# Patch embedding, gated long-convolution mixer, and top-2 mixture-of-experts feed-forward

A Trainium2 kernel in raw Bass, and a series of changes to it. Each change is traced through the code, then its result is given.

The kernel embeds image patches into ten token tiles, normalises them, and mixes them along the sequence with a long convolution whose first `PE_LAGS[i]` lags run on TensorE and whose remaining lags run on VectorE into `y[m]`. A softmax branch, shared by ScalarE and VectorE, scales that result before it is added to `v[m]`. A router then scores each token for eight experts; rows are scattered to expert tiles in DRAM, run through fp16 high/low split matmuls, and gathered back to be added into `h_tok`. The engines are ordered by named semaphores, and VectorE orders many of its own dependent instructions with the counter `dve_c`: `put` counts an instruction, `link` counts it and waits for everything counted so far, and `settle` only waits. The eight PSUM banks are shared in turn by embedding, convolution, gate and expert products.

## The inputs

The reference program's inputs, by name, type and shape:

~~~text
x: float32 [32, 3, 96, 96]
L0_tok_ln1_g: float32 [768]
L0_tok_ln1_b: float32 [768]
L0_tok_W: float32 [768, 192]
L0_tok_b: float32 [192]
L0_tok_ln2_g: float32 [192]
L0_tok_ln2_b: float32 [192]
L0_tok_cls_token: float32 [192]
L0_tok_pos_embed: float32 [1, 37, 192]
L0_attn_W_lin: float32 [576, 192]
L0_attn_b_lin: float32 [576]
L0_attn_conv_w: float32 [576, 1, 3]
L0_attn_conv_b: float32 [576]
L0_attn_W_out: float32 [192, 192]
L0_attn_b_out: float32 [192]
L0_attn_h_param: float32 [2, 192, 512]
L0_attn_win_b: float32 [1, 192, 1]
L0_attn_alphas: float32 [1, 192, 1]
L0_attn_Bmat: float32 [2, 1, 192, 1]
L0_ffn_input_ids: int32 [1, 512]
L0_ffn_gate_w: float32 [192, 8]
L0_ffn_gate_bias: float32 [8]
L0_ffn_w1: float32 [8, 192, 768]
L0_ffn_w2: float32 [8, 768, 192]
L0_ffn_w3: float32 [8, 192, 768]
L0_ffn_w1s: float32 [192, 768]
L0_ffn_w2s: float32 [768, 192]
L0_ffn_w3s: float32 [192, 768]
~~~

## The kernel

This version passes the check below. Parts that the changes do not touch are left out, as marked.

~~~python
from contextlib import ExitStack
import concourse.bass as bass
from concourse import mybir
ALU = mybir.AluOpType
ACT = mybir.ActivationFunctionType
F32 = mybir.dt.float32
F16 = mybir.dt.float16
I32 = mybir.dt.int32
AX = mybir.AxisListType
P = 128
B = 32
HB = 2
BH = B // HB
L = 37
LT = P // BH
TH = -(-L // LT)
LP = TH * LT
TILES = HB * TH
COLS = LP * BH
REAL = L * BH
PD = 768
FC = PD // P
D = 192
DT = D - P
ORDER = 2
PE_LAGS = (5, 10)
CB = REAL // 2
E = 8
I = 768
IC = I // P
EPS = 1e-5
LIMIT = 10.0
SILU_LIMIT = 9.999546021312975
SPLIT = COLS // 2
TOPK = 2
NX = E + 1
HI = I // 2
ROUTED = (TOPK * B * L + E * (P - 1)) // P
NT = TILES + ROUTED
GROUP = 8
GROUPS = (ROUTED - 2) // GROUP
assert TILES % 2 == 0 and ROUTED == GROUP * GROUPS + 2
ROW = 4 * P
XW = ROW // 2 + 1
SLOT = 6 * I + 2 * IC * D
W2_AT = 6 * I
CHUNKS = 3
CHUNK = 2 * I
RING = 3
KEPT = 7
TURNED = 4
C_BLIN, C_TAP, C_CONVB, C_ALPHA, C_WINB, C_BMAT = 0, 3, 12, 15, 16, 17
NCH = C_BMAT + ORDER
T_REAL, T_DOWN = 0, TILES
T_FULL, T_TILE = T_DOWN + TILES * E, T_DOWN + TILES * E + TILES
T_ID = T_TILE + ROUTED
T_PAD = T_ID + TILES
NTAB = T_PAD + ROUTED
def build(nc, xtok, pos, ident, steps, w_in, g1, b1, rows, cls, wlin_m, wlin_t, chan_m, chan_t,
          hp_m, hp_t, wout_m, wout_t, gate_m, gate_t, gate_b, tables, upper, w1, w3, w2, out):
    with ExitStack() as ctx:
        def sb(name, shape, dt=F32):
            return ctx.enter_context(nc.sbuf_tensor(name, shape, dt))
        def sem(name):
            return ctx.enter_context(nc.semaphore(name))
        ps = ctx.enter_context(nc.psum_tensor("ps", [P, 8, 512], F32))
        ps_tok = ps[:, 0:6, :].rearrange("p (a b) (h n) -> p a (b h) n", a=HB, h=2)
        ps_flat = ps[:, :, :].rearrange("p b n -> p (b n)")
        def psum16(bank, n):
            return ps[:, bank, 0:n // 2].bitcast(F16)
# ... lines 71 to 96 left out
        hp = [sb("hp_m_sb", [P, ORDER, L]), sb("hp_t_sb", [P, ORDER, L])]
        habs = [sb("habs_m", [P, ORDER, L]), sb("habs_t", [P, ORDER, L])]
        win = [sb("win_m", [P, L]), sb("win_t", [P, L])]
        hrec = sb("hrec", [P, ORDER, L])
        h0 = [sb("h0_m", [P, ORDER]), sb("h0_t", [P, ORDER])]
        step_sb = sb("step_sb", [P, L])
        gate = [sb("gate_m_sb", [P, E]), sb("gate_t_sb", [P, E])]
        gateb_sb = sb("gateb_sb", [P, E])
        stat = sb("stat", [P, TILES, 2, 6])
        mv = sb("mv", [P, TILES, 2])
        std = sb("std", [P, TILES])
        rstd = sb("rstd", [P, TILES])
        h_tok = sb("h_tok", [P, TILES, D])
# ... lines 110 to 129 left out
        LATE = 3
# ... lines 131 to 144 left out
        BLANK_IN = NX - LATE - 2
# ... lines 146 to 153 left out
        POS_AT = FC * (2 * D + P)
# ... lines 155 to 172 left out
        hhl = take(2, 2, HI, dtype=F16)
        hT = take(2, 2, 2 * HI, dtype=F16)
        ybuf = take(2, D)
        x_rows = nc.dram_tensor("x_rows", [ROUTED * P, XW], F32).ap()
        y_rows = nc.dram_tensor("y_rows", [(TOPK * TILES + ROUTED) * P, D], F32).ap()
        names = """s_small s_front s_out ones_set dve_c act_c pool_c wg_ready win_exp hw_ready habs_ready hsum_ready
            xf_turned xf_copied shift_ps shift_set wc_ready first_added cols_ready emb_ready emb_read var_ready std_ready utok_ready uT_ready u_ready zps_ready z_copied
            tap2_ready taps_done xT_ready exp_done rec_ready soft_ready sT_ready s_copied v_ready
            wout_ready o_ready gate_ps gexp gln gsq g1s g2s g3s pos_ready nmx_ready
            blank_set at_copied rows_cleared stats_done xhi_ready xlo_ready m_ready pre_ready pre_copied slots_ready place_ready s_scatter
            hi_split lo_split x_turned x_copied up_done silu_done clip_done h_ready hi_done lo_done h_turned ha_copied
            hb_copied down_done y_copied summed id16_set diag_ready v_base conv_ready s_turned h0_ready""".split()
        S = {n: sem(n) for n in names}
        (s_small, s_front, s_out, ones_set, dve_c, act_c, pool_c, wg_ready, win_exp, hw_ready, habs_ready, hsum_ready,
         xf_turned, xf_copied, shift_ps, shift_set, wc_ready, first_added, cols_ready, emb_ready, emb_read, var_ready, std_ready, utok_ready, uT_ready, u_ready, zps_ready, z_copied,
         tap2_ready, taps_done, xT_ready, exp_done, rec_ready, soft_ready, sT_ready, s_copied, v_ready,
         wout_ready, o_ready, gate_ps, gexp, gln, gsq, g1s, g2s, g3s, pos_ready, nmx_ready,
         blank_set, at_copied, rows_cleared, stats_done, xhi_ready, xlo_ready, m_ready, pre_ready, pre_copied, slots_ready, place_ready, s_scatter,
         hi_split, lo_split, x_turned, x_copied, up_done, silu_done, clip_done, h_ready, hi_done, lo_done, h_turned, ha_copied,
         hb_copied, down_done, y_copied, summed, id16_set, diag_ready, v_base, conv_ready, s_turned, h0_ready) = S.values()
        s_x = [sem(f"s_x{j}") for j in range(KEPT)]
# ... lines 194 to 204 left out
        NSMALL = 16 * len(small)
        NFRONT = 16 * len(later)
        N_DMAS = (3, 3, 1)
        EARLY = (NX - LATE) * CHUNKS
        def half(hb):
            return slice(64 * hb, 64 * hb + 64)
        def weights(e, q):
# ... lines 212 to 215 left out
        def loaded(eng, c):
            eng.wait_ge(s_w[c % RING], 16 * sum(N_DMAS[k % 3] for k in range(c + 1) if k % RING == c % RING))
        def at_least(eng, s, value):
            if not isinstance(value, int) or value > 0:
                eng.wait_ge(s, value)
        def load_chunk(eng, c):
# ... lines 222 to 226 left out
            if q < 2:
                eng.dma_start(stage[:, r, 0:I], src[e, 0:P, :]).then_inc(s_w[r], 16)
                for hb in range(HB):
                    eng.dma_start(stage[half(hb), r, I:2 * I], src[e, P:D, :]).then_inc(s_w[r], 16)
# ... lines 231 to 234 left out
        def _(sp):
            for dst, src in small:
                sp.dma_start(dst, src).then_inc(s_small, 16)
            for t in range(TILES):
                if t >= KEPT:
                    sp.wait_ge(stats_done, t - KEPT + 1)
                    sp.wait_ge(xf_turned, 2 * (t - KEPT + 1))
                sp.dma_start(xt[:, t % KEPT, :], xtok[t]).then_inc(s_x[t % KEPT], 16)
            for dst, src in later:
                sp.dma_start(dst, src).then_inc(s_front, 16)
            for c in range(RING):
                load_chunk(sp, c)
            for c in range(RING, NX * CHUNKS):
                load_chunk(sp, c)
                if c == RING:
                    sp.wait_ge(blank_set, 2)
                    sp.dma_start(x_rows.rearrange("(s p) n -> p s n", p=P), blank).then_inc(rows_cleared, 16)
            sp.wait_ge(s_scatter, 16 * TILES * TOPK)
            def load_x(s, par):
                sp.dma_start(xs_words[:, par, :], x_rows[bass.ts(s - TILES, P), :]).then_inc(s_xs[par], 16)
            def tiles(s0, n):
                for i in range(n):
                    sp.wait_ge(at_copied, s0 + i - TILES + 1)
                    load_x(s0 + i + 2, i % 2)
            load_x(TILES, 0)
            load_x(TILES + 1, 1)
            tiles(TILES, GROUP)
            with sp.Fori(1, GROUPS) as q:
                tiles(q * GROUP + TILES, GROUP)
            for par in range(2):
                sp.wait_ge(s_y[par], 8 * ROUTED)
            for t in range(TILES):
                n = min(LT, L - (t % TH) * LT) * BH
                sp.dma_start(gathered[0:n, t, :, :],
                             y_rows[0:TOPK * TILES * P, :].rearrange("(k t p) n -> p t k n", k=TOPK, t=TILES)[0:n, t, :, :]).then_inc(s_gather[t], 16)
            for hb in range(HB):
                for j in range(TH):
                    n = min(LT, L - j * LT)
                    sp.wait_ge(summed, hb * TH + j + 1)
                    sp.dma_start(out[hb * BH:(hb + 1) * BH, j * LT:j * LT + n, :].rearrange("b l e -> l b e"),
                                 h_tok[0:n * BH, hb * TH + j, :]).then_inc(s_out, 16)
            sp.wait_ge(s_out, 16 * TILES)
# ... lines 277 to 279 left out
            def link(ins):
                chain[0] += 1
                ins.then_inc(pool_c, 1)
                pool.wait_ge(pool_c, chain[0])
# ... lines 284 to 312 left out
            def scatter(k, t):
                n = min(LT, L - (t % TH) * LT) * BH
                pool.indirect_dma_start(x_rows, bass.IndirectOffsetOnAxis(slot_i[0:n, k, t:t + 1], 0),
                                        xr_words[0:n, t, :], None).then_inc(s_scatter, 16)
# ... lines 317 to 337 left out
            def store_y(i):
                pool.wait_ge(y_copied, TILES + i + 1)
                pool.wait_ge(at_copied, i + 1)
                pool.indirect_dma_start(y_rows, bass.IndirectOffsetOnAxis(y_at[:, i % 4, :], 0), ybuf[:, i % 2, :], None).then_inc(s_y[i % 2], 16)
# ... lines 342 to 348 left out
        def _(act):
            chain = [0]
            def link(ins):
                chain[0] += 1
                ins.then_inc(act_c, 1)
                act.wait_ge(act_c, chain[0])
# ... lines 355 to 358 left out
            def split_high(n):
                for c in range(done[0], done[0] + n):
                    e, q = divmod(c, CHUNKS)
                    r = c % RING
                    loaded(act, c)
                    if c == BLANK_IN * CHUNKS:
                        act.wait_ge(rows_cleared, 16)
                    w = weights(e, q)
                    if q < 2:
                        act.activation(w[:, 0:3:2, :], stage[:, r, :].rearrange("p (a n) -> p a n", a=2), ACT.Copy).then_inc(hi_split, 1)
                    else:
                        act.activation(w[:, 0, :], stage[:, r, 0:IC * D], ACT.Copy).then_inc(hi_split, 1)
                done[0] += n
# ... lines 372 to 374 left out
            def sqrt(n, halves=range(HB)):
                for hb in halves:
                    act.wait_ge(var_ready, 2 * n + hb + 1)
                    act.activation(std[:, hb * TH:(hb + 1) * TH], std[:, hb * TH:(hb + 1) * TH], ACT.Sqrt).then_inc(std_ready, 1)
# ... lines 379 to 400 left out
            def copy_uT(n, m, t):
                for hb in range(HB):
                    act.wait_ge(uT_ready, 2 * n + hb + 1)
                    act.activation(m[:, hb, :], ps_flat[:, hb * 2048:hb * 2048 + COLS], ACT.Copy).then_inc(u_ready, 1)
                    act.activation(t[half(hb), 0, :], ps_flat[half(hb), hb * 2048 + 1024:hb * 2048 + 1024 + COLS], ACT.Copy).then_inc(u_ready, 1)
            copy_uT(0, u[0], u[1])
            k = 0
            for n, (part, dst) in enumerate(((0, x[0]), (1, x[1]), (2, v))):
# ... lines 409 to 413 left out
                for m in range(2):
                    for hb in range(HB if m == 0 else 1):
                        for s in range(2):
                            act.wait_ge(zps_ready, k + 1)
                            act.activation(z[m][:, hb, s * SPLIT:(s + 1) * SPLIT], ps[:, 5 + k % 3, 0:SPLIT], ACT.Identity,
                                           bias=chan[m][:, C_BLIN + part:C_BLIN + part + 1]).then_inc(z_copied, 1)
                            k += 1
                act.wait_ge(z_copied, k)
                for m in range(2):
                    act.activation(dst[m][:, :, :], z[m][:, :, :], ACT.Identity, bias=chan[m][:, C_CONVB + part:C_CONVB + part + 1],
                                   scale=chan[m][:, C_TAP + 3 * part + 2:C_TAP + 3 * part + 3]).then_inc(tap2_ready, 1)
            def exps(i):
                act.wait_ge(nmx_ready, i + 1)
                for t in range(TILES):
                    act.activation(x_tok[i][:, t, :], ps_tok[:, t // TH, t % TH, 0:D], ACT.Exp, bias=mx[:, i, t:t + 1],
                                   accum_out=sums[:, i, t:t + 1]).then_inc(exp_done, 1)
            def scale_rows(i):
                act.wait_ge(rec_ready, i + 1)
                for t in range(TILES):
                    act.activation(x_tok[i][:, t, :], x_tok[i][:, t, :], ACT.Copy, scale=sums[:, i, t:t + 1]).then_inc(soft_ready, 1)
            def copy_back(i):
                for r in range(4):
                    act.wait_ge(s_turned, 4 * i + r + 1)
                    to = soft[i][0][:, r, :] if r < 2 else soft[i][1][half(r - 2), 0, :]
                    src = ps_flat[:, 3072:3072 + COLS] if r < 2 else ps_flat[half(r - 2), 3072:3072 + COLS]
                    act.activation(to, src, ACT.Copy).then_inc(s_copied, 1)
            exps(0)
            split_high(2)
            scale_rows(0)
            exps(1)
            copy_back(0)
            split_high(1)
            scale_rows(1)
            copy_back(1)
            split_high((NX - LATE) * CHUNKS - done[0] - 1)
            split_high(1)
            sqrt(3)
            for hb in range(HB):
                ts = slice(hb * TH, (hb + 1) * TH)
                act.wait_ge(utok_ready, TILES + (hb + 1) * TH)
                act.activation(xr[:, ts, 0:P], u_tok[:, ts, 0:P], ACT.Copy).then_inc(xhi_ready, 1)
                for r in range(2):
                    ins = act.activation(xr[:, ts, P + r * DT:P + (r + 1) * DT], u_tok[:, ts, P:D], ACT.Copy)
                    if r:
                        ins.then_inc(xhi_ready, 1)
            copy_uT(1, u[0], u[1])
            def silu(s, hh):
                k = 2 * s + hh
                act.wait_ge(up_done, k + 1)
                at_least(act, h_ready, k - 1)
                act.activation(sg[:, hh, :], ps[:, hh, 0:HI], ACT.Silu).then_inc(silu_done, 1)
            def high(s, hh):
                k = 2 * s + hh
# ... lines 467 to 469 left out
            def copy_x(s, par):
                act.wait_ge(x_turned, s + 1)
                at_least(act, up_done, 2 * s - 2)
                act.activation(xT[:, par, :, :].rearrange("p a n -> p (a n)"), psum16(6, ROW), ACT.Copy).then_inc(x_copied, 1)
            def copy_hb(s, par):
                act.wait_ge(h_turned, 2 * s + 2)
                at_least(act, down_done, s - 1)
                act.activation(hT[:, par, 1, :], psum16(5, 2 * HI), ACT.Copy).then_inc(hb_copied, 1)
            def tiles(s0, n, last=False):
                for i in range(n):
                    s, par = s0 + i, i % 2
                    silu(s, 0)
                    copy_hb(s - 1, 1 - par)
                    high(s, 0)
                    silu(s, 1)
                    if not (last and i == n - 1):
                        copy_x(s + 1, 1 - par)
                    high(s, 1)
# ... lines 488 to 511 left out
        def _(dve):
            chain = [0]
            def put(ins):
                chain[0] += 1
                ins.then_inc(dve_c, 1)
                return chain[0]
            def settle():
                dve.wait_ge(dve_c, chain[0])
            def link(ins):
                chain[0] += 1
                ins.then_inc(dve_c, 1)
                dve.wait_ge(dve_c, chain[0])
            def patch_stats(t):
                dve.wait_ge(s_x[t % KEPT], 16 * (t // KEPT + 1))
                for k in range(2):
                    put(dve.bn_stats(stat[:, t, k, :], xt[:, t % KEPT, k * PD // 2:(k + 1) * PD // 2]))
                settle()
                dve.bn_aggr(mv[:, t, :], stat[:, t, :, :]).then_inc(stats_done, 1)
            def variances(hb):
                ts = slice(hb * TH, (hb + 1) * TH)
                dve.wait_ge(stats_done, (hb + 1) * TH)
                settle()
                dve.tensor_scalar(std[:, ts], mv[:, ts, 1], EPS, None, ALU.add).then_inc(var_ready, 1)
            def norm_stats(src, hb):
                for t in range(hb * TH, (hb + 1) * TH):
                    put(dve.bn_stats(stat[:, t, 0, :], src[:, t, :]))
                settle()
                for t in range(hb * TH, (hb + 1) * TH):
                    put(dve.bn_aggr(mv[:, t, :], stat[:, t, 0:1, :]))
                variances(hb)
            def norm_scale(hb, n):
                t0 = hb * TH
                dve.wait_ge(std_ready, 2 * n + hb + 1)
                link(dve.reciprocal(rstd[:, t0:t0 + TH], std[:, t0:t0 + TH]))
            dve.wait_ge(s_small, NSMALL)
            dve.wait_ge(ones_set, 1)
            for c in range(FC):
                dve.tensor_scalar(wg_sb[:, c, :], w_sb[:, c, :], g1_sb[:, c:c + 1], None, ALU.mult).then_inc(wg_ready, 1)
                dve.tensor_scalar(b1_wide[:, c, :], ones[:, :], b1_sb[:, c:c + 1], None, ALU.mult).then_inc(wg_ready, 1)
            dve.wait_ge(win_exp, 2)
            for k in range(2):
                link(dve.tensor_scalar(win[k][:, :], win[k][:, :], chan[k][:, C_WINB:C_WINB + 1], None, ALU.add))
                dve.tensor_tensor(hp[k][:, :, :], hp[k][:, :, :], win[k][:, :].rearrange("p (a n) -> p a n", a=1).to_broadcast([P, ORDER, L]),
                                  ALU.mult).then_inc(hw_ready, 1)
            patch_stats(0)
            dve.wait_ge(cols_ready, 1)
            dve.scalar_tensor_tensor(out=wg_sb, in0=ps[:, 5, 0:D].rearrange("p (a n) -> p a n", a=1).to_broadcast([P, FC, D]),
                                     scalar=-1.0 / PD, in1=wg_sb, op0=ALU.mult, op1=ALU.add).then_inc(wc_ready, 1)
            for t in range(1, TH):
                patch_stats(t)
            variances(0)
            dve.wait_ge(hsum_ready, 1)
            link(dve.reciprocal(hrec[:, :, :], ps[:, 4, 256:256 + ORDER * L].rearrange("p (o l) -> p o l", o=ORDER)))
            dve.tensor_tensor(shift[:, :], ps[:, 4, 0:D], rows_sb[:, 0, :], ALU.add).then_inc(shift_set, 1)
            dve.wait_ge(shift_set, 1)
            for k in range(2):
                link(dve.tensor_tensor(hp[k][:, :, :], hp[k][:, :, :], hrec[:, :, :], ALU.mult))
                dve.tensor_tensor(h0[k][:, :], hp[k][:, :, 0], chan[k][:, C_BMAT:C_BMAT + ORDER], ALU.add).then_inc(h0_ready, 1)
            for t in range(TH, TILES):
                patch_stats(t)
            variances(1)
            for hb in range(HB):
# ... lines 574 to 576 left out
                for t in range(t0, t0 + TH):
                    dve.wait_ge(emb_ready, t0 + min((t - t0) // 2 * 2 + 2, TH))
                    dve.scalar_tensor_tensor(out=u_tok[:, t, :], in0=ps_tok[:, t // TH, t % TH, 0:D], scalar=rstd[:, t:t + 1],
                                             in1=shift[:, :], op0=ALU.mult, op1=ALU.add).then_inc(emb_read, 1)
                dve.wait_ge(emb_read, t0 + TH)
                norm_stats(u_tok, hb)
            for hb in range(HB):
                t0 = hb * TH
                ts = slice(t0, t0 + TH)
                norm_scale(hb, 1)
                for t in range(t0, t0 + TH):
                    put(dve.tensor_scalar(h_tok[:, t, :], u_tok[:, t, :], mv[:, t, 0:1], rstd[:, t:t + 1], ALU.subtract, ALU.mult))
                settle()
                link(dve.tensor_tensor(h_tok[:, ts, :], h_tok[:, ts, :], rows_sb[:, 1:2, :].to_broadcast([P, TH, D]), ALU.mult))
                dve.wait_ge(pos_ready, 1)
                link(dve.tensor_tensor(h_tok[:, ts, :], h_tok[:, ts, :], pos_sb[:, :, :], ALU.add))
                link(dve.tensor_copy(h_tok[0:BH, t0, :], cls_sb[:, :]))
                norm_stats(h_tok, hb)
            for hb in range(HB):
                t0 = hb * TH
                ts = slice(t0, t0 + TH)
                norm_scale(hb, 2)
                for t in range(t0, t0 + TH):
                    dve.tensor_scalar(u_tok[:, t, :], h_tok[:, t, :], mv[:, t, 0:1], rstd[:, t:t + 1], ALU.subtract, ALU.mult).then_inc(utok_ready, 1)
            dve.wait_ge(utok_ready, TILES)
            for hb in range(HB):
                ts = slice(hb * TH, (hb + 1) * TH)
                put(dve.tensor_tensor(h_tok[:, ts, :], h_tok[:, ts, :], rows_sb[:, 3:4, :].to_broadcast([P, TH, D]), ALU.add))
            settle()
            def row_max(i):
                dve.wait_ge(xT_ready, i + 1)
                link(dve.tensor_reduce(mx[:, i, :].rearrange("p (h t) -> p h t", h=HB), ps_tok[:, :, 0:TH, 0:D], AX.X, ALU.max))
                dve.tensor_scalar(mx[:, i, :], mx[:, i, :], -1.0, None, ALU.mult).then_inc(nmx_ready, 1)
            def row_scale(i):
                dve.wait_ge(exp_done, TILES * (i + 1))
                dve.reciprocal(sums[:, i, :], sums[:, i, :]).then_inc(rec_ready, 1)
            for n, (part, dst) in enumerate(((0, x[0]), (1, x[1]), (2, v))):
                dve.wait_ge(tap2_ready, 2 * n + 2)
                z = zs[n % 2]
                done = [0, 0]
                for back in (1, 2):
                    for m in range(2):
                        o = back * BH
                        tap = chan[m][:, C_TAP + 3 * part + 2 - back:C_TAP + 3 * part + 3 - back]
                        if back == 2:
                            dve.wait_ge(dve_c, done[m])
                        ins = dve.scalar_tensor_tensor(out=dst[m][:, :, o:], in0=z[m][:, :, 0:COLS - o], scalar=tap,
                                                       in1=dst[m][:, :, o:], op0=ALU.mult, op1=ALU.add)
                        if back == 1:
                            done[m] = put(ins)
                        else:
                            ins.then_inc(taps_done, 1)
                dve.wait_ge(taps_done, 2 * n + 2)
                if part == 1:
                    row_max(0)
                if part == 2:
                    for m in range(2):
                        dve.tensor_tensor(v[m][:, :, :], v[m][:, :, :], u[m][:, :, :], ALU.add).then_inc(v_base, 1)
            dve.wait_ge(v_base, 2)
            between = {PE_LAGS[0] + 4: lambda: row_scale(0), PE_LAGS[0] + 8: lambda: row_max(1),
                       PE_LAGS[0] + 13: lambda: row_scale(1)}
            for i in range(ORDER):
                first = PE_LAGS[i]
                done = [put(dve.memset(y[m][:, :, 0:first * BH], 0.0)) for m in range(2)]
                for j in range(first, L):
                    o = j * BH
                    if i == 0 and j in between:
                        between[j]()
                    for m in range(2):
                        dve.wait_ge(dve_c, done[m])
                        if j == first:
                            ins = dve.tensor_scalar(y[m][:, :, o:REAL], v[m][:, :, 0:REAL - o], hp[m][:, i, j:j + 1], None, ALU.mult)
                        else:
                            ins = dve.scalar_tensor_tensor(out=y[m][:, :, o:REAL], in0=v[m][:, :, 0:REAL - o], scalar=hp[m][:, i, j:j + 1],
                                                           in1=y[m][:, :, o:REAL], op0=ALU.mult, op1=ALU.add)
                        done[m] = put(ins)
                dve.wait_ge(conv_ready, i + 1)
                dve.wait_ge(s_copied, 4 * (i + 1))
                for m in range(2):
                    n = HB if m == 0 else 1
                    both = y[m][:, :, 0:REAL].rearrange("p h (b c) -> p h b c", b=2)
                    dve.wait_ge(dve_c, done[m])
                    done[m] = put(dve.tensor_tensor(both, both, ps[:, 4 * m:4 * m + 2 * n, 0:CB].rearrange("p (h b) c -> p h b c", h=n), ALU.add))
                for m in range(2):
                    dve.wait_ge(dve_c, done[m])
                    done[m] = put(dve.tensor_tensor(y[m][:, :, 0:REAL], y[m][:, :, 0:REAL], soft[i][m][:, :, 0:REAL], ALU.mult))
                for m in range(2):
                    dve.wait_ge(dve_c, done[m])
                    dve.tensor_tensor(v[m][:, :, 0:REAL], v[m][:, :, 0:REAL], y[m][:, :, 0:REAL], ALU.add).then_inc(v_ready, 1)
                dve.wait_ge(v_ready, 2 * (i + 1))
            for hb in range(HB):
                t0 = hb * TH
                ts = slice(t0, t0 + TH)
                dve.wait_ge(o_ready, (hb + 1) * TH)
                link(dve.tensor_tensor(h_tok[:, ts, :], h_tok[:, ts, :], ps_tok[:, hb, 0:TH, 0:D], ALU.add))
                norm_stats(h_tok, hb)
            for hb in range(HB):
                t0 = hb * TH
                norm_scale(hb, 3)
                for t in range(t0, t0 + TH):
                    dve.tensor_scalar(u_tok[:, t, :], h_tok[:, t, :], mv[:, t, 0:1], rstd[:, t:t + 1], ALU.subtract, ALU.mult).then_inc(utok_ready, 1)
            for hb in range(HB):
                ts = slice(hb * TH, (hb + 1) * TH)
                dve.wait_ge(xhi_ready, 2 * (hb + 1))
                dve.tensor_tensor(xr[:, ts, 2 * P:3 * P], u_tok[:, ts, 0:P], xr[:, ts, 0:P], ALU.subtract).then_inc(xlo_ready, 1)
                for r in range(2):
                    ins = dve.tensor_tensor(xr[:, ts, 3 * P + r * DT:3 * P + (r + 1) * DT], u_tok[:, ts, P:D],
                                            xr[:, ts, P:P + DT], ALU.subtract)
                    if r:
                        ins.then_inc(xlo_ready, 1)
            dve.wait_ge(gate_ps, 1)
            G = gs
            link(dve.tensor_copy(G[:, 6, :].rearrange("p (h n) -> p h n", h=HB), ps[:, 4:6, 0:TH * E]))
            link(dve.tensor_scalar(G[:, 7, :], G[:, 6, :], -1.0, None, ALU.mult))
            dve.tensor_tensor(G[:, 0, :], G[:, 6, :], G[:, 7, :], ALU.max).then_inc(g1s, 1)
            dve.wait_ge(gexp, 1)
            dve.tensor_scalar(G[:, 2, :], G[:, 1, :], 1.0, None, ALU.add).then_inc(g2s, 1)
            dve.wait_ge(g2s, 1)
            link(dve.tensor_scalar(G[:, 8, :], G[:, 2, :], 1.0, None, ALU.subtract))
# ... lines 696 to 703 left out
            def v3(k):
                return G[:, k, :].rearrange("p (t e) -> p t e", e=E)
            def over(k):
                return gr[:, k, :].rearrange("p (t a) -> p t a", a=1).to_broadcast([P, TILES, E])
# ... lines 708 to 723 left out
            def copy_counts():
                dve.wait_ge(pre_ready, 1)
                dve.tensor_copy(counts[:, :, :], ps[:, 7, 0:2 * TILES * E].rearrange("p (k n) -> p k n", k=2)).then_inc(pre_copied, 1)
                dve.wait_ge(pre_copied, 1)
            def sum_counts():
                link(dve.memset(run[:, 0, :], 0.0))
                for t in range(TILES):
                    link(dve.tensor_tensor(run[:, t + 1, :], run[:, t, :], counts[:, 1, t * E:(t + 1) * E], ALU.add))
# ... lines 732 to 764 left out
            def clip(s, hh):
                dve.wait_ge(up_done, 2 * s + hh + 1)
                dve.tensor_scalar(uc[:, hh, :], ps[:, 2 + hh, 0:HI], LIMIT, -LIMIT, ALU.min, ALU.max).then_inc(clip_done, 1)
# ... lines 768 to 774 left out
            def low(s, hh):
                k = 2 * s + hh
                dve.wait_ge(hi_done, k + 1)
                dve.tensor_tensor(hhl[:, hh, 1, :], hid[:, hh, :], hhl[:, hh, 0, :], ALU.subtract).then_inc(lo_done, 1)
            def copy_ha(s, par):
                dve.wait_ge(h_turned, 2 * s + 1)
                at_least(dve, down_done, s - 1)
                dve.tensor_copy(hT[:, par, 0, :], psum16(4, 2 * HI)).then_inc(ha_copied, 1)
            def add_y(s):
                dve.wait_ge(down_done, s + 1)
                dve.tensor_tensor(h_tok[:, s, :], h_tok[:, s, :], ps[:, 7, 0:D], ALU.add).then_inc(y_copied, 1)
            def copy_y(s, par, n_stored):
                dve.wait_ge(down_done, s + 1)
                at_least(dve, s_y[par], n_stored)
                dve.tensor_copy(ybuf[:, par, :], ps[:, 7, 0:D]).then_inc(y_copied, 1)
            def activate(s, hh):
                clip(s, hh)
                hidden(s, hh)
                low(s, hh)
            router = {(0, 0): lambda: largest(0), (0, 1): lambda: (largest(1), chosen()), (1, 0): lambda: (copy_counts(), sum_counts()),
                      (1, 1): lambda: (first_tiles(), token_slots()), (3, 1): tile_places, (4, 1): token_weights}
            for s in range(TILES):
                for hh in range(2):
# ... lines 798 to 802 left out
                    if (s, hh) in router:
                        router[s, hh]()
            def tiles(s0, n, stored=None):
                for i in range(n):
                    s, par = s0 + i, i % 2
                    activate(s, 0)
                    activate(s, 1)
                    if stored is None and i == 0:
                        add_y(s - 1)
                    else:
                        copy_y(s - 1, 1 - par, 16 * ((i - 1) // 2 + (0 if stored is None else stored)))
                    copy_ha(s, par)
            tiles(TILES, GROUP)
            with dve.Fori(1, GROUPS) as q:
                tiles(q * GROUP + TILES, GROUP, stored=q * (GROUP // 2))
            tiles(NT - 2, 2, stored=(ROUTED - 2) // 2)
            copy_y(NT - 1, 1, 16 * (ROUTED // 2 - 1))
            for t in range(TILES + 1):
                for k in range(TOPK):
                    a = t - k
                    if not 0 <= a < TILES:
                        continue
                    if k == 0:
                        dve.wait_ge(s_gather[a], 16)
                    else:
                        dve.wait_ge(first_added, a + 1)
                    n = min(LT, L - (a % TH) * LT) * BH
                    dve.scalar_tensor_tensor(out=h_tok[0:n, a, :], in0=gathered[0:n, a, k, :], scalar=wk[0:n, k, a:a + 1], in1=h_tok[0:n, a, :],
                                             op0=ALU.mult, op1=ALU.add).then_inc((first_added, summed)[k], 1)
        @block.tensor
        def _(pe):
            def mm(o, lhsT, rhs, first, last):
                return pe.matmul(o, lhsT, rhs, start=first, stop=last, skip_group_check=True)
            pe.wait_ge(s_small, NSMALL)
            pe.wait_ge(ones_set, 1)
            pe.wait_ge(wg_ready, 2 * FC)
            for c in range(FC):
                last = mm(ps[:, 5, 0:D], ones[:, :], wg_sb[:, c, :], c == 0, c == FC - 1)
            last.then_inc(cols_ready, 1)
            for c in range(FC):
                last = mm(ps[:, 4, 0:D], b1_wide[:, c, :], w_sb[:, c, :], c == 0, c == FC - 1)
            last.then_inc(shift_ps, 1)
            pe.wait_ge(habs_ready, 2)
            mm(ps[:, 4, 256:256 + ORDER * L], ones[:, :], habs[0][:, :, :].rearrange("p o l -> p (o l)"), True, False)
            mm(ps[:, 4, 256:256 + ORDER * L], ones[0:64, :], habs[1][0:64, :, :].rearrange("p o l -> p (o l)"), False, True).then_inc(hsum_ready, 1)
            def turn_patches(t):
                pe.wait_ge(s_x[t % KEPT], 16 * (t // KEPT + 1))
                for h in range(2):
                    at_least(pe, xf_copied, 2 * t + h - 1)
                    for i in range(FC // 2):
                        c = h * FC // 2 + i
                        last = pe.transpose(ps[:, 6 + h, i * P:(i + 1) * P], xt[:, t % KEPT, c * P:(c + 1) * P], id_sb[:, :])
                    last.then_inc(xf_turned, 1)
            def embed(t):
                pe.wait_ge(xf_copied, 2 * t + 2)
                for c in range(FC):
                    last = mm(ps_tok[:, t // TH, t % TH, 0:D], xf[:, t % TURNED, c, :], wg_sb[:, c, :], c == 0, c == FC - 1)
                last.then_inc(emb_ready, 1)
            turn_patches(0)
            pe.wait_ge(wc_ready, 1)
            for t in range(1, TILES):
                turn_patches(t)
                if t - 1 == TH:
                    pe.wait_ge(shift_set, 1)
                embed(t - 1)
            embed(TILES - 1)
            pe.wait_ge(emb_ready, TILES)
            def transpose_tail(hb, o, t, src=u_tok):
                if hb == 0:
                    return pe.transpose(ps_flat[0:DT, o:o + P], src[:, t, P:D], id_sb[:, :])
                return pe.transpose(ps_flat[:, o:o + P], src[:, t, D - P:D], id_sb[:, :])
            def transpose_u(n):
                for hb in range(HB):
                    for j in range(TH):
                        t = hb * TH + j
                        pe.wait_ge(utok_ready, n * TILES + t + 1)
                        o = hb * 2048 + j * P
                        pe.transpose(ps_flat[:, o:o + P], u_tok[:, t, 0:P], id_sb[:, :])
                        last = transpose_tail(hb, o + 1024, t)
                    last.then_inc(uT_ready, 1)
# ... lines 883 to 926 left out
            def long_conv(i):
                pe.wait_ge(diag_ready, 2 * sum(PE_LAGS[0:i + 1]))
                for a in range(3):
                    m, hb = divmod(a, HB)
# ... lines 931 to 939 left out
            pe.wait_ge(taps_done, 2)
            pe.wait_ge(z_copied, k)
            to_tokens(0)
            pe.wait_ge(taps_done, 4)
# ... lines 944 to 954 left out
            for t in range(TILES):
                hb, j = divmod(t, TH)
                cs = slice(j * P, (j + 1) * P)
                mm(ps_tok[:, t // TH, t % TH, 0:D], v[0][:, hb, cs], wout[0][:, :], True, False)
                mm(ps_tok[:, t // TH, t % TH, 0:D], v[1][half(hb), 0, cs], wout[1][half(hb), :], False, True).then_inc(o_ready, 1)
            pe.wait_ge(var_ready, 8)
            transpose_u(1)
            pe.wait_ge(u_ready, 8)
            for t in range(TILES):
                hb, j = divmod(t, TH)
                cs = slice(j * P, (j + 1) * P)
                mm(ps[:, 4 + hb, j * E:(j + 1) * E], u[0][:, hb, cs], gate[0][:, :], True, False)
                last = mm(ps[:, 4 + hb, j * E:(j + 1) * E], u[1][half(hb), 0, cs], gate[1][half(hb), :], False, True)
            last.then_inc(gate_ps, 1)
            def count():
                pe.wait_ge(m_ready, 1)
                n8 = TILES * E
                mm(ps[:, 7, 0:n8], upper_sb[:, :], gs[:, 12, :], True, True)
                mm(ps[:, 7, n8:2 * n8], ones[:, :], gs[:, 12, :], True, True).then_inc(pre_ready, 1)
            def turn_x(s, rows):
                at_least(pe, x_copied, s)
                for a in range(4):
                    last = pe.transpose(psum16(6, ROW)[:, a * P:(a + 1) * P], rows[:, a * P:(a + 1) * P], id16[:, :])
                last.then_inc(x_turned, 1)
            def up(s, par, hh, place):
                pe.wait_ge(x_copied, s + 1)
                at_least(pe, h_ready, 2 * s + hh - 1)
                for n in range(2):
                    for i, (a, b) in enumerate(((0, 0), (0, 1), (2, 0), (1, 2), (3, 2))):
                        at = place + (n * 3 * I + b * I + hh * HI)
                        last = mm(ps[:, 2 * n + hh, 0:HI], xT[:, par, a, :], w16[:, bass.ds(at, HI)], i == 0, i == 4)
                last.then_inc(up_done, 1)
            def turn_h(s, hh):
                k = 2 * s + hh
                pe.wait_ge(lo_done, k + 1)
                at_least(pe, (ha_copied, hb_copied)[hh], s)
                for a in range(2 * IC // 2):
                    last = pe.transpose(psum16(4 + hh, 2 * HI)[:, a * P:(a + 1) * P],
                                        hhl[:, hh, :, :].rearrange("p a n -> p (a n)")[:, a * P:(a + 1) * P], id16[:, :])
                last.then_inc(h_turned, 1)
            def down(s, par, place):
                pe.wait_ge(ha_copied, s + 1)
                pe.wait_ge(hb_copied, s + 1)
                at_least(pe, y_copied, s)
                for c in range(IC):
                    hh, i = divmod(c, IC // 2)
                    for a, b in ((0, 0), (0, 1), (1, 0)):
                        at = place + (W2_AT + b * IC * D + c * D)
                        last = mm(ps[:, 7, 0:D], hT[:, par, hh, a * HI + i * P:a * HI + (i + 1) * P], w16[:, bass.ds(at, D)],
                                  c == 0 and a == b == 0, c == IC - 1 and a == 1)
                last.then_inc(down_done, 1)
            def place_of(s):
                return pe.value_load(place_i[0:1, bass.ds(s - TILES, 1)], min_val=0, max_val=E * SLOT)
            def turn_loaded(s, par, n):
                pe.wait_ge(s_xs[par], n)
                turn_x(s, xs[:, par, :])
            def turn_shared(s):
                pe.wait_ge(xlo_ready, 2 * (s // TH + 1))
                turn_x(s, xr[:, s, :])
            pe.wait_ge(id16_set, 1)
            turn_shared(0)
            pe.wait_ge(lo_split, CHUNKS)
            for s in range(TILES):
                up(s, s % 2, 0, 0)
                if s > 0:
                    turn_h(s - 1, 1)
                if s == 1:
                    count()
# ... lines 1023 to 1029 left out
                        pe.wait_ge(pre_copied, 1)
                    down(s - 1, 1 - s % 2, 0)
                turn_h(s, 0)
            pe.wait_ge(place_ready, 1)
            pe.wait_ge(lo_split, NX * CHUNKS)
            def tiles(s0, n, loads, first=False, last=False):
                here = place_of(s0)
                before = 0 if first else place_of(s0 - 1)
                for i in range(n):
                    s, par = s0 + i, i % 2
                    up(s, par, 0, here)
                    turn_h(s - 1, 1)
                    up(s, par, 1, here)
                    if not (last and i == n - 1):
                        turn_loaded(s + 1, 1 - par, 16 * (loads + (i + 1) // 2))
                    down(s - 1, 1 - par, before)
                    before = here
                    if i + 1 < n:
                        here = place_of(s + 1)
                    turn_h(s, 0)
            tiles(TILES, GROUP, 1, first=True)
            with pe.Fori(1, GROUPS) as q:
                tiles(q * GROUP + TILES, GROUP, q * (GROUP // 2) + 1)
            tiles(NT - 2, 2, ROUTED // 2, last=True)
            turn_h(NT - 1, 1)
            down(NT - 1, 1, place_of(NT - 1))
def kernel(**inputs):
# ... lines 1057 to 1061 left out
    def tiles(m):
        n = m.shape[2]
        padded = np.zeros((HB, LP, BH, n), f32)
        padded[:, :m.shape[1]] = m.reshape(HB, BH, m.shape[1], n).transpose(0, 2, 1, 3)
        return padded.reshape(TILES, P, n)
    def wide(row):
        return np.ascontiguousarray(np.broadcast_to(row, (P,) + row.shape))
    def split(m):
        return np.ascontiguousarray(m[:P]), np.concatenate([m[P:], m[P:]])
    patches = a["x"].reshape(B, 3, 6, 16, 6, 16).transpose(0, 2, 4, 3, 5, 1).reshape(B, 36, PD)
# ... lines 1072 to 1088 left out
        "cls": np.broadcast_to(a["L0_tok_cls_token"], (BH, D)),
    }
    ins["wlin_m"], ins["wlin_t"] = split(a["L0_attn_W_lin"].T)
    ins["chan_m"], ins["chan_t"] = split(chan)
    ins["hp_m"], ins["hp_t"] = split(a["L0_attn_h_param"].transpose(1, 0, 2)[:, :, :L])
    ins["wout_m"], ins["wout_t"] = split(a["L0_attn_W_out"].T)
    ins["gate_m"], ins["gate_t"] = split(a["L0_ffn_gate_w"])
    ins["gate_b"] = wide(a["L0_ffn_gate_bias"])
    table = np.zeros((P, NTAB), f32)
    where = np.arange(P)[:, None] // BH + LT * (np.arange(TILES)[None, :] % TH)
    table[:, T_REAL:T_REAL + TILES] = where < L
    table[:, T_DOWN:T_FULL] = np.tile(np.arange(E, 0, -1), TILES)
    table[:, T_FULL:T_TILE] = P * np.arange(TILES)
# ... lines 1102 to 1109 left out
    for name, m in ins.items():
        arrays["in_" + name] = np.ascontiguousarray(m)
        args.append(nc.dram_tensor("in_" + name, m.shape, F32, kind="ExternalInput").ap())
    args.append(nc.dram_tensor("out_0", (B, L, D), F32, kind="ExternalOutput").ap())
# ... lines 1114 to 1117 left out
~~~

## The check

Each version is built for the chip and then run in the instruction-level simulator with its race detector on. The run must end, and the outputs must be finite and agree with the reference within bounds. A version can fail by a data race (a PSUM bank conflict among them), a semaphore race, a deadlock, NaN or inf, wrong values, a read of memory that it has not written, or a refusal by the build. The simulator fills memory that was never written with NaN and refuses most reads of bytes that still belong to an earlier tile.

## Change 1, to the kernel above

~~~diff
--- before.py
+++ after.py
@@ -637,19 +637,18 @@
                        PE_LAGS[0] + 13: lambda: row_scale(1)}
             for i in range(ORDER):
                 first = PE_LAGS[i]
-                done = [put(dve.memset(y[m][:, :, 0:first * BH], 0.0)) for m in range(2)]
+                for m in range(2):
+                    link(dve.memset(y[m][:, :, 0:first * BH], 0.0))
                 for j in range(first, L):
                     o = j * BH
                     if i == 0 and j in between:
                         between[j]()
                     for m in range(2):
-                        dve.wait_ge(dve_c, done[m])
                         if j == first:
-                            ins = dve.tensor_scalar(y[m][:, :, o:REAL], v[m][:, :, 0:REAL - o], hp[m][:, i, j:j + 1], None, ALU.mult)
+                            link(dve.tensor_scalar(y[m][:, :, o:REAL], v[m][:, :, 0:REAL - o], hp[m][:, i, j:j + 1], None, ALU.mult))
                         else:
-                            ins = dve.scalar_tensor_tensor(out=y[m][:, :, o:REAL], in0=v[m][:, :, 0:REAL - o], scalar=hp[m][:, i, j:j + 1],
-                                                           in1=y[m][:, :, o:REAL], op0=ALU.mult, op1=ALU.add)
-                        done[m] = put(ins)
+                            link(dve.scalar_tensor_tensor(out=y[m][:, :, o:REAL], in0=v[m][:, :, 0:REAL - o], scalar=hp[m][:, i, j:j + 1],
+                                                          in1=y[m][:, :, o:REAL], op0=ALU.mult, op1=ALU.add))
                 dve.wait_ge(conv_ready, i + 1)
                 dve.wait_ge(s_copied, 4 * (i + 1))
                 for m in range(2):
~~~

The change replaces the per-half `done[m]` waits in the vector engine's convolution loop with `link`, so each memset and each lag's instruction is waited for before the next. Two things are to be checked: whether `done[m]`, still read after the loop, is bound and its waits can be met, and whether every write of `y[m]` has completed before the add from `ps` reads it.

The tap loop earlier in the same function runs `done = [0, 0]` and then `done[m] = put(ins)` for `back == 1`, so `done` is bound when the lines after the convolution read it. Those counts lie below the later `chain[0]`. For `i = 0` two memsets and 64 lag instructions each pass `link`, whose wait is for the full `chain[0]`, so `dve_c` is beyond both old counts when `dve.wait_ge(dve_c, done[m])` comes. For `i = 1` the list holds the counts of the first order's multiplies, which were already waited for ahead of the `v[m]` updates. Neither wait can block.

With `first = 5` the memset covers columns 0 to 79 of `y[m]` and lag 5 writes columns 80 to 591, which together make `REAL` = 592. Each later lag reads `y[m]` only after the preceding `link` has waited. The last one, `j = 36` and `m = 1`, waits for a count that includes every memset and lag of both halves, and the add from `ps` follows it. The add and multiply then set `done[m]` anew through `put`, so the multiply and the `v[m]` update wait for real counts.

Verdict: it passes the check.

Result: the version passed the check.

## Change 2, on top of change 1

~~~diff
--- before.py
+++ after.py
@@ -637,8 +637,7 @@
                        PE_LAGS[0] + 13: lambda: row_scale(1)}
             for i in range(ORDER):
                 first = PE_LAGS[i]
-                for m in range(2):
-                    link(dve.memset(y[m][:, :, 0:first * BH], 0.0))
+                done = [put(dve.memset(y[m][:, :, 0:first * BH], 0.0)) for m in range(2)]
                 for j in range(first, L):
                     o = j * BH
                     if i == 0 and j in between:
@@ -654,13 +653,8 @@
                 for m in range(2):
                     n = HB if m == 0 else 1
                     both = y[m][:, :, 0:REAL].rearrange("p h (b c) -> p h b c", b=2)
-                    dve.wait_ge(dve_c, done[m])
-                    done[m] = put(dve.tensor_tensor(both, both, ps[:, 4 * m:4 * m + 2 * n, 0:CB].rearrange("p (h b) c -> p h b c", h=n), ALU.add))
-                for m in range(2):
-                    dve.wait_ge(dve_c, done[m])
-                    done[m] = put(dve.tensor_tensor(y[m][:, :, 0:REAL], y[m][:, :, 0:REAL], soft[i][m][:, :, 0:REAL], ALU.mult))
-                for m in range(2):
-                    dve.wait_ge(dve_c, done[m])
+                    link(dve.tensor_tensor(both, both, ps[:, 4 * m:4 * m + 2 * n, 0:CB].rearrange("p (h b) c -> p h b c", h=n), ALU.add))
+                    link(dve.tensor_tensor(y[m][:, :, 0:REAL], y[m][:, :, 0:REAL], soft[i][m][:, :, 0:REAL], ALU.mult))
                     dve.tensor_tensor(v[m][:, :, 0:REAL], v[m][:, :, 0:REAL], y[m][:, :, 0:REAL], ALU.add).then_inc(v_ready, 1)
                 dve.wait_ge(v_ready, 2 * (i + 1))
             for hb in range(HB):
@@ -816,18 +810,16 @@
                 tiles(q * GROUP + TILES, GROUP, stored=q * (GROUP // 2))
             tiles(NT - 2, 2, stored=(ROUTED - 2) // 2)
             copy_y(NT - 1, 1, 16 * (ROUTED // 2 - 1))
-            for t in range(TILES + 1):
+            for t in range(TILES):
+                n = min(LT, L - (t % TH) * LT) * BH
+                dve.wait_ge(s_gather[t], 16)
                 for k in range(TOPK):
-                    a = t - k
-                    if not 0 <= a < TILES:
-                        continue
-                    if k == 0:
-                        dve.wait_ge(s_gather[a], 16)
+                    ins = dve.scalar_tensor_tensor(out=h_tok[0:n, t, :], in0=gathered[0:n, t, k, :], scalar=wk[0:n, k, t:t + 1],
+                                                   in1=h_tok[0:n, t, :], op0=ALU.mult, op1=ALU.add)
+                    if k == TOPK - 1:
+                        ins.then_inc(summed, 1)
                     else:
-                        dve.wait_ge(first_added, a + 1)
-                    n = min(LT, L - (a % TH) * LT) * BH
-                    dve.scalar_tensor_tensor(out=h_tok[0:n, a, :], in0=gathered[0:n, a, k, :], scalar=wk[0:n, k, a:a + 1], in1=h_tok[0:n, a, :],
-                                             op0=ALU.mult, op1=ALU.add).then_inc((first_added, summed)[k], 1)
+                        link(ins)
         @block.tensor
         def _(pe):
             def mm(o, lhsT, rhs, first, last):
~~~

The change issues the `y` memsets through `put`, runs each half's add, multiply and `v` update in turn with `link`, and combines the gathered experts tile by tile. Two things are to be checked: whether the memset columns of `y[m]` are complete before the add from `ps` reads them, and whether the two updates of `h_tok[0:n, t, :]` are ordered without `first_added`.

The two memsets now go through `put`, which raises `chain[0]` by two without waiting. For `first = 5` they cover columns 0 to 79 of `y[m]`, and the first lag instruction writes columns 80 to 591 and reads only `v[m]` and `hp[m]`, so it does not meet them. Its `link` waits for a `chain[0]` that counts both memsets; they are complete 63 lag instructions before the add. The add and the multiply each end in `link`, so the multiply and the `v[m]` update read finished data. The update for `m = 0` may overlap the work for `m = 1`, which touches `y[1]` and `v[1]`; `dve.wait_ge(v_ready, 2 * (i + 1))` closes both before the next memsets.

In the combine, `dve.wait_ge(s_gather[t], 16)` covers the one DMA into `gathered[0:n, t, :, :]`. The `k = 0` update goes through `link`, so `dve_c` must count it before `k = 1` reads `h_tok[0:n, t, :]`. The printed steps of the `dve.Fori` body, `clip`, `low`, `copy_ha` and `copy_y`, raise semaphores of their own, so they do not push `dve_c` ahead of `chain[0]`; the body of `hidden` is left out. Of the two updates, only `k = 1` raises `summed`, once per tile, matching the sync queue's wait for `hb * TH + j + 1`.

Verdict: it passes the check.

Result: the version passed the check.

## Change 3, on top of change 2

~~~diff
--- before.py
+++ after.py
@@ -643,11 +643,13 @@
                     if i == 0 and j in between:
                         between[j]()
                     for m in range(2):
+                        dve.wait_ge(dve_c, done[m])
                         if j == first:
-                            link(dve.tensor_scalar(y[m][:, :, o:REAL], v[m][:, :, 0:REAL - o], hp[m][:, i, j:j + 1], None, ALU.mult))
+                            ins = dve.tensor_scalar(y[m][:, :, o:REAL], v[m][:, :, 0:REAL - o], hp[m][:, i, j:j + 1], None, ALU.mult)
                         else:
-                            link(dve.scalar_tensor_tensor(out=y[m][:, :, o:REAL], in0=v[m][:, :, 0:REAL - o], scalar=hp[m][:, i, j:j + 1],
-                                                          in1=y[m][:, :, o:REAL], op0=ALU.mult, op1=ALU.add))
+                            ins = dve.scalar_tensor_tensor(out=y[m][:, :, o:REAL], in0=v[m][:, :, 0:REAL - o], scalar=hp[m][:, i, j:j + 1],
+                                                           in1=y[m][:, :, o:REAL], op0=ALU.mult, op1=ALU.add)
+                        done[m] = put(ins)
                 dve.wait_ge(conv_ready, i + 1)
                 dve.wait_ge(s_copied, 4 * (i + 1))
                 for m in range(2):
~~~

The change replaces `link` in the vector engine's convolution loop with `put` and a wait on `done[m]`, so the two halves of `y` are waited for separately. Two things are to be checked: whether each lag's instruction on `y[m]` starts after the previous one on that half has completed, and whether the last write of each `y[m]` has completed before the add from `ps` reads it.

Before each lag instruction stands `dve.wait_ge(dve_c, done[m])`, where `done[m]` is the count that `put` returned for the previous write of the same half, or for its memset at `j = first`. Lag `j` on `y[m]` thus starts after lag `j - 1` on `y[m]` has been counted, and the first place holds.

Count `dve_c` from just before the memsets at `i = 0`. The memsets are 1 and 2, lags 5 to 35 give 62 more, and the `link` in `row_max(1)` gives one, so lag 35 ends at 65 with `m = 1`. At `j = 36`, `m = 0` waits for 64 and is number 66; `m = 1` waits for 65 and is number 67. After that come only `conv_ready` and `s_copied`, which concern `ps` and `soft`. The version it starts from no longer waits on `done[m]` here, so the `m = 0` add reads `y[0]` with VectorE's own work confirmed only through 65, while write 66 of `y[0]` is unconfirmed.

The Trainium skill's page "VectorE: DVE Perf Modes" says one intervening operation removed its measured stale reads, and number 67 intervenes here, so the stale read may not show on a chip. The race detector still requires the wait.

Verdict: it fails with a data race.

Result: the version failed with a data race.

~~~text
RaceCondition: Single-core race (core 0)
READ(slots) without proper synchronization with prior op WRITE(slots) which is DVE instruction #228, but this READ is only synchronized with DVE instructions through #227.
Prior Instruction I-1947 : DVE TensorScalarPtr wait:S[dve_c]>=160 out=[dt.float32@slots_set+25152:[[31104, 128], [640, 2], [1, 16]]] in=[dt.float32@slots_set+22656:[[31104, 128], [640, 2], [1, 16]], dt.float32@hp_m_sb_set+36:[[74, 128], [1, 1]], dt.float32@slots_set+25152:[[31104, 128], [640, 2], [1, 16]]] op0=AluOpType.mult reverse0=False op1=AluOpType.add reverse1=False apply_transpose=False is_tensor_scalar_addr=False is_scalar_tensor_tensor=True is_tensor_tensor_scan=False negate_second_output=False  update:S[dve_c]++1
[cut]
~~~
